# A change to a kernel

A Trainium2 kernel in raw Bass. Each change is traced through the code before it is run; then its result is given, and at the end why.

## The kernel

This version passes the check below. Parts that the changes do not touch are left out, as marked.

~~~python
from contextlib import ExitStack
import concourse.bass as bass
from concourse import mybir
F32 = mybir.dt.float32
ALU = mybir.AluOpType
ACT = mybir.ActivationFunctionType
AX = mybir.AxisListType
P = 128
class Turn:
    def __init__(self, bank, full, free, turn):
        self.bank, self.full, self.free = bank, full, free
        self.before, self.after = turn, turn + 1
class Banks:
    def __init__(self, banks, fulls, frees):
        self.places = list(zip(banks, fulls, frees))
        self.taken, self.at = 0, {}
    def take(self, name):
        turn, b = divmod(self.taken, len(self.places))
        self.taken += 1
        self.at[name] = Turn(*self.places[b], turn)
        return self.at[name]
class Passed:
    def __init__(self, eng):
        self.eng, self.values = eng, {}
    def wait_ge(self, sem, value):
        if self.values.get(id(sem), 0) < value:
            self.eng.wait_ge(sem, value)
            self.values[id(sem)] = value
class Steps:
    def __init__(self, gen, steps, first, final):
        self.gen, self.steps, self.first, self.final, self.done = gen, steps, first, final, 0
    def at(self, moment):
        if not self.first <= moment <= self.final:
            return
        upto = (moment - self.first + 1) * self.steps // (self.final - self.first + 1)
        while self.done < upto:
            next(self.gen, None)
            self.done += 1
        if moment == self.final:
            for _ in self.gen:
                pass
class Halves:
    def __init__(self, gen, count, first, final):
        self.gen, self.count, self.first, self.final, self.done = gen, count, first, final, 0
    def at(self, moment):
        while self.done < self.count and self.done * (self.final - self.first) < self.count * (moment - self.first):
            next(self.gen)
            self.done += 1
    def rest(self):
        while self.done < self.count:
            next(self.gen)
            self.done += 1
def build(nc, d, out):
    NB, T, H = d["L0_attn_x"].shape
    INNER = d["L0_attn_W_dt"].shape[0]
    NS = d["L0_attn_A_log"].shape[1]
    E, I, _ = d["L0_ffn_gate_proj"].shape
    NMOD = 6
    TT, HK, DK = T // P, H // P, INNER // P
    BC = 2 * NS
    NGRP, GRP = 4, E // 4
    EPS = 1e-5
    NEG, TAKEN = -3.0e38, 1.0e38
    NEAR = 2e-38
    NU = 2 * NS
    NG = NB * NU
    RING, AHEAD = 5, 2
    SUMS, LATER = 4, NS // 2 - 2
    B_RING, C_RING, W_RING = 4, 3, 2
    B_LEAD, C_LEAD = 3, 2
    HB = 2
    FAR = 1e30
    SLOWEST = 1e-25
    MOE_RING = 2
    EXPERTS_AT = (38, 131)
    EP = E // 2
    LAST_EXPERTS_AT = (37, 136)
    HALVES = 4 * (E + 1)
    EARLY = 4
    ACT_LAG, DVE_LAG, POOL_LAG, SP_LAG = 1, 2, 3, 2
    TAIL = 14
    HT = T // 2
    W2 = 2 * H
    ROUTE_V = 18
    assert I == P and DK == 4 and TT * H == 2 * T
    ctx = ExitStack()
    with ctx:
        def sb(name, shape, dt=F32):
            return ctx.enter_context(nc.sbuf_tensor(name, shape, dt))
        def sem(name):
            return ctx.enter_context(nc.semaphore(name))
# ... lines 92 to 110 left out
        xt = sb("xt", [P, 2, TT, H])
# ... lines 112 to 114 left out
        ga_row = sb("ga_row", [P, H])
        gb_row = sb("gb_row", [P, H])
        mod_col = sb("mod_col", [P, 2 * HK])
        xb = sb("xb", [P, DK + 2, T])
# ... lines 119 to 132 left out
        w_all = sb("w_all", [P, W_RING, 2, HT])
        sums = sb("sums", [P, TT])
        squares = sb("squares", [P, TT])
        nmean = sb("nmean", [P, TT])
# ... lines 137 to 158 left out
        wmod = ring[:, 0:2 * NMOD * H].rearrange("p (k n) -> p k n", k=2)
        stage = [xt[:, q, :, :].rearrange("p t h -> p (t h)") for q in range(2)] + [
            act[:, :, :, :].rearrange("p r j t -> p (r j t)")]
        c_t = dtx[:, 0, 0:2 * NB].rearrange("p (k b) -> p k b", k=2)
# ... lines 163 to 167 left out
        mbank = ctx.enter_context(nc.psum_tensor("mbank", [P, T], F32))
        hbank = [ctx.enter_context(nc.psum_tensor(f"hbank{k}", [P, 2, T], F32)) for k in range(HB)]
        wbank = [ctx.enter_context(nc.psum_tensor(f"wbank{k}", [P, T], F32)) for k in range(3)]
        mod_dram = nc.dram_tensor("mod_scratch", (NB, NMOD * H), F32, kind="Internal").ap()
        bc_dram = nc.dram_tensor("bc_scratch", (NB, BC, T), F32, kind="Internal").ap()
        w_dram = nc.dram_tensor("w_scratch", (NB, E, T), F32, kind="Internal").ap()
        weights_in, mod_w_in, stage_in = sem("weights_in"), sem("mod_w_in"), [sem(f"stage{k}_in") for k in range(3)]
        x_in, res_in, mods_in = sem("x_in"), sem("res_in"), sem("mods_in")
        ga_in, gb_in, cols_in = sem("ga_in"), sem("gb_in"), sem("cols_in")
        mod_out, row_out = sem("mod_out"), sem("row_out")
        consts = sem("consts")
        scaled_w, a_exp, c_act, c_dve, mod_act, mod_dve = (
            sem(n) for n in ("scaled_w", "a_exp", "c_act", "c_dve", "mod_act", "mod_dve"))
        norm_a, norm_p, normed, conv_act, conv_v, silu_act = (
            sem(n) for n in ("norm_a", "norm_p", "normed", "conv_act", "conv_v", "silu_act"))
        soft_act, dtx_made, dt_cut = sem("soft_act"), sem("dtx_made"), sem("dt_cut")
        gate_act, bc_made, bc_out, w_made, w_stored = (
            sem(n) for n in ("gate_act", "bc_made", "bc_out", "w_made", "w_stored"))
        b_in, c_in = [sem(f"b{k}_in") for k in range(B_RING)], [sem(f"c{k}_in") for k in range(C_RING)]
        w_loaded = [sem(f"w{k}_loaded") for k in range(W_RING)]
        proj_v, route_v, route_act = sem("proj_v"), sem("route_v"), sem("route_act")
        rnorm_a, rnorm_p, rnormed = sem("rnorm_a"), sem("rnorm_p"), sem("rnormed")
        driven, decayed, scanned, c_scaled, added = (
            sem(n) for n in ("driven", "decayed", "scanned", "c_scaled", "added"))
        summed = [sem(f"summed{k}") for k in range(2)]
        etanhed, weighted, down_done, moe_v, moe_out = (
            sem(n) for n in ("etanhed", "weighted", "down_done", "moe_v", "moe_out"))
        work = Banks(wbank, [sem(f"work{k}_full") for k in range(3)], [sem(f"work{k}_free") for k in range(3)])
        chunks = []
        for q in range(0, E, 4):
            chunks.append((d["L0_ffn_gate_proj"][q:q + 4].rearrange("e i h -> i e h"), gate_t[:, q:q + 4, :, :], False))
            chunks.append((d["L0_ffn_up_proj"][q:q + 4].rearrange("e i h -> i e h"), up_t[:, q:q + 4, :, :], False))
            chunks.append((d["L0_ffn_down_proj"][q:q + 4].rearrange("e (k h) i -> h e k i", h=P),
                           down_t[:, q:q + 4, :], True))
        stage_loads = [4 if split else 1 for _, _, split in chunks]
        def staged(n):
            return 16 * sum(stage_loads[k] for k in range(n % 3, n + 1, 3))
        def x1_ready(need, row):
            for h in range(2):
                t = work.at["proj", row, h]
                need.wait_ge(t.free, t.after)
        def xb_ready(need, row):
            t = work.at["conv", row, DK - 1]
            need.wait_ge(t.free, t.after)
        def unit_freed(need, g):
            p, u = divmod(g, NS)
            if u < 4:
                need.wait_ge(added, 2 * p + u // 2 + 1)
            else:
                need.wait_ge(summed[u % 2], 16 * (LATER * p + (u - 4) // 2 + 1))
        def xb_at(row, q):
            return q if q < 2 else 2 + (q - 2) + 2 * (row % 2)
        def streams(slot, stage):
            behind, coming = slot - 1, slot + 1
            plan = [] if slot else [("chunks", 0, 2 * (len(chunks) - EARLY), 4, 40)]
            if behind >= 0:
                plan += [("mix1", behind, 4, 6, 9), ("load_res", behind, 1, 12, 12), ("load_gb", behind, 1, 55, 58),
                         ("project", behind, 4, 13, 18), ("stats", behind, 5, 20, 26),
                         ("turn", behind, 4, 28, 28), ("pick", behind, 5, 30, 32), ("weigh", behind, 2, 36, 37)]
            plan += [("step_sizes1", slot, 9, 1, 7), ("load_ga", slot, 1, 44, 54), ("gates", slot, 9, 34, 42),
                     ("mix0", slot, 4, 54, 62)]
            if coming < NB:
                plan += [("load_x", coming, 1, 25, 31), ("norms", coming, 12, 31, 45), ("turn_in", coming, 2, 54, 55),
                         ("silu_first", coming, 6, 57, 60), ("silu_last", coming, 6, 61, 65),
                         ("rows_bc", coming, 3, 81, 83),
                         ("step_sizes0", coming, 9, 73, 81)]
            return [Steps(stage[name](row), n, first, final) for name, row, n, first, final in plan if name in stage]
        def first_row(stage, begun=None):
            for name in ("load_x", "norms", "turn_in", "silu_first", "silu_last", "rows_bc", "step_sizes0"):
                if name in stage:
                    for _ in begun if begun and name == "norms" else stage[name](0):
                        pass
        def last_streams(stage):
            last = NB - 1
            plan = [("load_res", last, 1, 7, 13), ("mix1", last, 4, 5, 5), ("project", last, 4, 6, 6),
                    ("stats", last, 5, 6, 8), ("turn", last, 4, 12, 13), ("load_gb", last, 1, 14, 26),
                    ("pick", last, 5, 11, 11), ("weigh", last, 2, 24, 25)]
            return [Steps(stage[name](row), n, first, final) for name, row, n, first, final in plan if name in stage]
        def experts_of(row, gen):
            return Halves(gen(row), HALVES, *EXPERTS_AT) if 0 <= row < NB else None
        def experts_at(older, young, moment):
            if older:
                older.at(moment + 3 * NU)
            if young:
                young.at(moment)
        SMALL_LOADS = [(c_t[:, k, :], d["L0_c"][:, k * P:(k + 1) * P].rearrange("b p -> p b")) for k in range(2)]
        SMALL_LOADS += [(wmod, d["L0_wmod"].rearrange("(k p) n -> p k n", p=P))]
        N_MOD_LOADS = len(SMALL_LOADS)
        SMALL_LOADS += [(w_in[:, :, :], d["L0_attn_W_in"].rearrange("(k p) n -> p k n", p=P)),
                        (w_dt[:, :, :], d["L0_attn_W_dt"].rearrange("(k p) n -> p k n", p=P))]
        SMALL_LOADS += [(w_bc[:, :, 0:NS], d["L0_attn_W_B"].rearrange("(k p) n -> p k n", p=P)),
# ... lines 259 to 264 left out
        SMALL_LOADS += [(dst[:, :], d["L0_attn_" + src].rearrange("(k p) -> p k", p=P))
                        for dst, src in ((conv_b, "conv_b"), (b_dt, "b_dt"), (d_par, "D_param"),
                                         (n_scale, "norm_scale"), (n_bias, "norm_bias"))]
        SMALL_LOADS += [(choice_bias[:, :], d["L0_ffn_e_bias"].rearrange("(a e) -> a e", a=1).to_broadcast([P, E]))]
        N_LOADS = len(SMALL_LOADS) - N_MOD_LOADS
        ctx.enter_context(nc.allow_non_contiguous_dma(reason="small vectors onto partitions"))
        block = ctx.enter_context(nc.Block())
        @block.tensor
        def _(eng):
            need = Passed(eng)
            def fill(name):
                t = work.take(name)
                if t.before:
                    need.wait_ge(t.free, t.before)
                return t
            def transposes(name, src, width, full):
                t = work.at[name]
                for q in range(TT):
                    m = eng.transpose(t.bank[0:width, q * P:(q + 1) * P], src(q), ident[:, :])
                m.then_inc(full, 1)
            def turn_in(row):
                for k in range(HK):
                    t = fill(("xn", row, k))
                    need.wait_ge(normed, 2 * row + 2)
                    transposes(("xn", row, k), lambda q: z2[:, q, k * P:(k + 1) * P], P, t.full)
                    yield
            def silu_inputs(row, pair):
                xn = work.at["xn", row, HK - 1]
                for q in (2 * pair, 2 * pair + 1):
                    t = fill(("conv", row, q))
                    need.wait_ge(xn.free, xn.after)
                    for k in range(HK):
                        m = eng.matmul(t.bank[:, :], w_in[:, k, q * P:(q + 1) * P], xn_t[:, k, :],
                                       start=k == 0, stop=k == HK - 1)
                    m.then_inc(t.full, 1)
                    yield
                    yield
                    yield
            def step_sizes(row, pair):
                for m_ in (2 * pair, 2 * pair + 1):
                    t = fill(("dt", row, m_))
                    xb_ready(need, row)
                    for k in range(DK):
                        m = eng.matmul(t.bank[:, :], w_dt[:, k, m_ * P:(m_ + 1) * P], xb[:, xb_at(row, k), :],
                                       start=k == 0, stop=k == DK - 1)
                    m.then_inc(t.full, 1)
                    yield
                    yield
                    yield
            def rows_bc(row):
                t = fill(("bc", row))
                xb_ready(need, row)
                for k in range(DK):
                    m = eng.matmul(t.bank[0:BC, :], w_bc[:, k, :], xb[:, xb_at(row, k), :], start=k == 0,
                                   stop=k == DK - 1)
                m.then_inc(t.full, 1)
                yield
                yield
                yield
            def gates(row):
                xn = work.at["xn", row, HK - 1]
                for q in range(DK):
                    t = fill(("gate", row, q))
                    need.wait_ge(xn.free, xn.after)
                    for k in range(HK):
                        m = eng.matmul(t.bank[:, :], w_in[:, k, (DK + q) * P:(DK + q + 1) * P], xn_t[:, k, :],
                                       start=k == 0, stop=k == HK - 1)
                    m.then_inc(t.full, 1)
                    yield
                    yield
            def project(row):
                for h in range(2):
                    t = fill(("proj", row, h))
# ... lines 338 to 348 left out
                    yield
            def turn(row):
                for k in range(HK):
                    t = fill(("h2", row, k))
# ... lines 353 to 365 left out
            def weigh(row):
                t = fill(("w", row))
                need.wait_ge(route_v, ROUTE_V * (row + 1))
                transposes(("w", row), lambda q: w_tok[:, q, :], E, t.full)
                yield
                yield
            def turn_chunks():
                for n in range(len(chunks)):
                    for half in range(2):
                        t = fill(("turned", n, half))
                        need.wait_ge(stage_in[n % 3], staged(n))
                        for c in range(4):
                            m = eng.transpose(t.bank[:, c * P:(c + 1) * P],
                                              stage[n % 3][:, (4 * half + c) * P:(4 * half + c + 1) * P], ident[:, :])
                        m.then_inc(t.full, 1)
                        yield
            def experts(row):
# ... lines 383 to 386 left out
                for s in range(E + 1):
# ... lines 388 to 399 left out
                    for j in range(2):
                        if s:
                            h, first = divmod(s - 1, EP)
                            e = 2 * first + j
                            need.wait_ge(weighted, n)
                            if e == 0 and 2 * row + h:
                                need.wait_ge(moe_out, 2 * row + h)
                            for u in range(TT // 2):
                                m = eng.matmul(mbank[:, u * H:(u + 1) * H],
                                               act[:, (n - 1) % MOE_RING, j, u * P:(u + 1) * P], down_t[:, e, :],
                                               start=(e == 0 and u == 0), stop=(e == E - 1), skip_group_check=True)
                            if j:
                                m.then_inc(down_done, 1)
                        yield
            def mix(row, pair):
# ... lines 415 to 463 left out
        def _(eng):
            need = Passed(eng)
            def silu_inputs(row, pair):
                for q in (2 * pair, 2 * pair + 1):
# ... lines 468 to 470 left out
                    eng.scalar_tensor_tensor(out=cv[:, 1:T], in0=t.bank[:, 0:T - 1], scalar=conv_w[:, q, 0:1],
                                             in1=cv[:, 1:T], op0=ALU.mult, op1=ALU.add).then_inc(conv_v, 1)
                    need.wait_ge(conv_v, 2 * n - 1)
                    eng.scalar_tensor_tensor(out=cv[:, 0:T - 1], in0=t.bank[:, 1:T], scalar=conv_w[:, q, 2:3],
                                             in1=cv[:, 0:T - 1], op0=ALU.mult, op1=ALU.add).then_inc(conv_v, 1)
                    yield
                    yield
# ... lines 478 to 484 left out
            def step_sizes(row, q):
                for m_ in (2 * q, 2 * q + 1):
                    t = work.at["dt", row, m_]
                    yield
                    need.wait_ge(soft_act, 4 * (DK * row + m_ + 1))
                    eng.tensor_tensor(dt[:, m_, :], dt[:, m_, :], t.bank[:, :], ALU.add).then_inc(t.free, 1)
                    yield
                    yield
            def gates(row):
                for q in range(DK):
                    t = work.at["gate", row, q]
                    need.wait_ge(gate_act, DK * row + q + 1)
                    eng.scalar_tensor_tensor(out=gz[:, q, :], in0=gz[:, q, :], scalar=1.0, in1=t.bank[:, :],
                                             op0=ALU.add, op1=ALU.mult).then_inc(t.free, 1)
                    yield
                    yield
            def project(row):
                for h in range(2):
                    t, n = work.at["proj", row, h], 2 * row + h + 1
# ... lines 504 to 511 left out
                    eng.tensor_tensor(xt[:, row % 2, tiles, :], rows, xt[:, row % 2, tiles, :],
                                      ALU.add).then_inc(t.free, 1)
                    yield
                    yield
            def pick(row):
# ... lines 517 to 521 left out
                eng.scalar_tensor_tensor(out=r_ch[:, :, :], in0=tanhs, scalar=0.5, in1=bias, op0=ALU.mult,
                                         op1=ALU.add).then_inc(route_v, 1)
                eng.tensor_scalar(r_s[:, :, :], tanhs, 1.0, None, ALU.add).then_inc(route_v, 1)
                need.wait_ge(route_v, at + 2)
                eng.scalar_tensor_tensor(out=tanhs, in0=tanhs, scalar=0.5, in1=bias, op0=ALU.mult,
                                         op1=ALU.add).then_inc(route_v, 1)
                members = r_ch[:, :, :].rearrange("p t (g m) -> p (t g) m", m=GRP)
                banked = t.bank[:, 0:TT * E].rearrange("p (g m) -> p g m", m=GRP)
                g_bank, cnt = t.bank[:, 160:176], t.bank[:, 176:192]
                before = t.bank[:, 192:256].rearrange("p (t j i) -> p t j i", t=TT, j=NGRP)
                need.wait_ge(route_v, at + 3)
                eng.tensor_tensor(r_two[:, :, 0:3], banked[:, :, 0:3], members[:, :, 1:4], ALU.add).then_inc(route_v, 1)
                eng.tensor_tensor(r_two[:, :, 3:5], banked[:, :, 0:2], members[:, :, 2:4], ALU.add).then_inc(route_v, 1)
                eng.tensor_tensor(r_two[:, :, 5:6], banked[:, :, 0:1], members[:, :, 3:4], ALU.add).then_inc(route_v, 1)
                need.wait_ge(route_v, at + 6)
                eng.tensor_reduce(r_g[:, :], r_two[:, :, :], AX.X, ALU.max).then_inc(route_v, 1)
# ... lines 538 to 540 left out
                g = r_g[:, :].rearrange("p (t g) -> p t g", g=NGRP)
                this = g.rearrange("p t (g a) -> p t g a", a=1).to_broadcast([P, TT, NGRP, NGRP])
                other = g_bank.rearrange("p (t g) -> p t g", g=NGRP).rearrange("p t (a g) -> p t a g", a=1).to_broadcast([P, TT, NGRP, NGRP])
                low = lower[:, :, :].rearrange("p (a j) i -> p a j i", a=1).to_broadcast([P, TT, NGRP, NGRP])
                need.wait_ge(route_v, at + 5)
                eng.tensor_tensor(before, other, this, ALU.subtract).then_inc(route_v, 1)
# ... lines 547 to 549 left out
                eng.tensor_reduce(cnt, before.rearrange("p t j i -> p (t j) i"), AX.X,
                                  ALU.add).then_inc(route_v, 1)
                need.wait_ge(route_v, at + 8)
                eng.scalar_tensor_tensor(
                    out=r_tmp[:, :, 0:E].rearrange("p t (g m) -> p t g m", m=GRP),
                    in0=cnt.rearrange("p (t g a) -> p t g a", t=TT, a=1).to_broadcast([P, TT, NGRP, GRP]),
                    scalar=1.5, in1=members.rearrange("p (t g) m -> p t g m", t=TT), op0=ALU.is_lt,
                    op1=ALU.mult).then_inc(t.free, 1)
# ... lines 558 to 572 left out
                need.wait_ge(route_v, at + 13)
                eng.tensor_reduce(r_den[:, :], r_w[:, :, :], AX.X, ALU.add).then_inc(route_v, 1)
                need.wait_ge(route_v, at + 14)
                eng.reciprocal(r_rec[:, :], r_den[:, :]).then_inc(route_v, 1)
                need.wait_ge(route_v, at + 15)
                eng.tensor_tensor(w_tok[:, :, :], r_w[:, :, 0:E], r_rec[:, :].rearrange(
                    "p (t a) -> p t a", a=1).to_broadcast([P, TT, E]), ALU.mult).then_inc(route_v, 1)
                assert at + 16 == ROUTE_V * (row + 1)
                yield
            def experts(row):
                for s in range(E + 1):
                    n = E * row + s
                    a = act[:, n % MOE_RING, :, :].rearrange("p j t -> p (j t)")
                    if s < E:
                        t = work.at["gates2", row, s]
                        need.wait_ge(etanhed, n + 1)
                        eng.scalar_tensor_tensor(out=a, in0=etanh[:, :], scalar=1.0, in1=t.bank[:, :], op0=ALU.add,
                                                 op1=ALU.mult).then_inc(t.free, 1)
                    yield
                    if s < E:
                        g, t = t, work.at["ups2", row, s]
                        need.wait_ge(t.full, t.after)
                        need.wait_ge(g.free, g.after)
                        eng.tensor_tensor(a, a, t.bank[:, :], ALU.mult).then_inc(t.free, 1)
                    yield
                    yield
                    if s in (EP, E):
                        h = s // EP - 1
                        tiles = slice(h * TT // 2, (h + 1) * TT // 2)
                        need.wait_ge(down_done, n)
                        need.wait_ge(gb_in, 16 * (row + 1))
                        sums = mbank[:, :].rearrange("p (t h) -> p t h", h=H)
                        eng.tensor_tensor(sums, sums, gb_row[:, :].rearrange("p (a h) -> p a h", a=1).to_broadcast(
                            [P, TT // 2, H]), ALU.mult).then_inc(moe_v, 1)
                        need.wait_ge(moe_v, 2 * row + h + 1)
                        eng.tensor_tensor(xt[:, row % 2, tiles, :], sums, xt[:, row % 2, tiles, :],
                                          ALU.add).then_inc(moe_out, 1)
                    yield
            def scan(g):
                need.wait_ge(driven, g + 1)
                need.wait_ge(decayed, 2 * g + 2)
                h = hbank[g % HB][:, :, :].rearrange("p a t -> p (a t)")
                eng.tensor_tensor_scan(h, h, unit[:, g % RING, :, :].rearrange("p a t -> p (a t)"), 0.0, ALU.mult,
                                       ALU.add).then_inc(scanned, 1)
            def times_c(g):
                s = g % C_RING
                need.wait_ge(c_in[s], 16 * (g // C_RING + 1))
                need.wait_ge(scanned, g + 1)
                eng.tensor_tensor(unit[:, g % RING, :, :], hbank[g % HB][:, :, :],
                                  c_bc[:, s:s + 1, :].to_broadcast([P, 2, T]), ALU.mult).then_inc(c_scaled, 1)
            def mix(row, pair):
                for q in (2 * pair, 2 * pair + 1):
                    t = work.at["y", row, q]
                    need.wait_ge(t.full, t.after)
                    eng.tensor_tensor(gz[:, q, :], gz[:, q, :], t.bank[:, :], ALU.mult).then_inc(t.free, 1)
                    yield
                    yield
            def turn_chunks():
                for n, (_, dst, split) in enumerate(chunks):
                    yield
                    t = work.at["turned", n, 1]
                    o = dst[:, 2:4, :].rearrange("p e h -> p (e h)") if split else dst[:, 2:4, :, :].rearrange(
                        "p e k i -> p (e k i)")
                    need.wait_ge(t.full, t.after)
                    eng.tensor_scalar(o, t.bank[:, :], 0.5 if split else 1.0, None, ALU.mult).then_inc(t.free, 1)
                    yield
            need.wait_ge(c_act, 1)
            eng.scalar_tensor_tensor(out=c_si, in0=c_th, scalar=1.0, in1=c_t, op0=ALU.add,
                                     op1=ALU.mult).then_inc(c_dve, 1)
            need.wait_ge(c_dve, 1)
# ... lines 643 to 650 left out
            for q in (1, 4):
                eng.tensor_scalar(modr[:, q * H:(q + 1) * H], modr[:, q * H:(q + 1) * H], 1.0, None, ALU.add)
            for n, q in enumerate((2, 5)):
                row = modr[:, q * H:(q + 1) * H]
# ... lines 655 to 657 left out
                need.wait_ge(mod_dve, 3 * n + 2)
                eng.scalar_tensor_tensor(out=row, in0=gsgn, scalar=-1.0, in1=gabs, op0=ALU.add,
                                         op1=ALU.mult).then_inc(mod_dve, 1)
            need.wait_ge(weights_in, 16 * N_LOADS)
            eng.tensor_scalar(conv_w[:, :, :], conv_w[:, :, :], 0.5, None, ALU.mult).then_inc(scaled_w, 1)
            eng.tensor_scalar(conv_b[:, :], conv_b[:, :], 0.5, None, ALU.mult).then_inc(scaled_w, 1)
            eng.tensor_scalar(w_out[:, :, :], w_out[:, :, :], 0.5, None, ALU.mult).then_inc(scaled_w, 1)
            eng.tensor_scalar(choice_bias[:, :], choice_bias[:, :], 0.5, None, ALU.add).then_inc(scaled_w, 1)
            need.wait_ge(consts, 2)
            for m_ in range(DK):
# ... lines 668 to 672 left out
            for _ in range(2 * EARLY):
                next(turning)
            stage_of = {"silu_first": lambda r: silu_inputs(r, 0),
                        "silu_last": lambda r: silu_inputs(r, 1), "gates": gates,
                        "step_sizes0": lambda r: step_sizes(r, 0), "step_sizes1": lambda r: step_sizes(r, 1),
                        "mix0": lambda r: mix(r, 0), "mix1": lambda r: mix(r, 1),
                        "project": project, "pick": pick, "chunks": lambda r: turning}
            first_row(stage_of)
            older = None
            for slot in range(NB + 1):
                run = slot < NB
                beside = streams(slot, stage_of) if run else last_streams(stage_of)
                young = experts_of(slot - 1, experts) if run else Halves(
                    experts(NB - 1), HALVES, *LAST_EXPERTS_AT)
# ... lines 687 to 703 left out
        def _(eng):
            need = Passed(eng)
            def row_sums(src, out, done):
                for q in range(TT):
                    i = eng.activation(src[:, q, :], src[:, q, :], ACT.Identity, accum_out=out[:, q:q + 1])
                i.then_inc(done, 1)
            def row_squares(src, mean, out, done, at):
                for q in range(TT):
                    if q >= 2:
                        need.wait_ge(done, at + q - 1)
                    eng.activation(z2[:, q % 2, :], src[:, q, :], ACT.Square, bias=mean[:, q:q + 1],
                                   accum_out=out[:, q:q + 1]).then_inc(done, 1)
            def norm_apply(src, dst, scale, bias, done):
                for q in range(TT):
                    i = eng.activation(dst[:, q, :], src[:, q, :], ACT.Identity, bias=bias[:, q:q + 1],
                                       scale=scale[:, q:q + 1])
                i.then_inc(done, 1)
# ... lines 721 to 751 left out
            def turn_in(row):
                for k in range(HK):
                    t = work.at["xn", row, k]
                    need.wait_ge(t.full, t.after)
                    eng.activation(xn_t[:, k, :], t.bank[:, :], ACT.Identity, bias=n_bias[:, k:k + 1],
                                   scale=n_scale[:, k:k + 1]).then_inc(t.free, 1)
                    yield
# ... lines 759 to 773 left out
            def step_sizes(row, q):
                for m_ in (2 * q, 2 * q + 1):
# ... lines 776 to 788 left out
                    yield
            def rows_bc(row):
                t = work.at["bc", row]
                need.wait_ge(t.full, t.after)
                if row >= 2:
                    need.wait_ge(w_stored, 16 * (row - 1))
                elif row:
                    need.wait_ge(bc_out, 16 * row)
                eng.activation(rows_out[:, :], t.bank[0:BC, :], ACT.Copy).then_inc(t.free, 1)
                yield
                yield
                yield
            def gates(row):
                for q in range(DK):
                    t = work.at["gate", row, q]
                    need.wait_ge(t.full, t.after)
                    if row:
                        p = work.at["proj", row - 1, 1]
                        need.wait_ge(p.full, p.after)
                    eng.activation(gz[:, q, :], t.bank[:, :], ACT.Tanh, scale=0.5).then_inc(gate_act, 1)
                    yield
                    yield
            def stats(row):
                x1_ready(need, row)
                xb_ready(need, min(row + 1, NB - 1))
# ... lines 814 to 823 left out
                yield
            def turn(row):
                for k in range(HK):
                    t = work.at["h2", row, k]
# ... lines 828 to 841 left out
            def weigh(row):
                t = work.at["w", row]
                need.wait_ge(t.full, t.after)
                need.wait_ge(bc_out, 16 * (min(row + 1, NB - 1) + 1))
                eng.activation(rows_out[0:E, :], t.bank[0:E, :], ACT.Copy).then_inc(t.free, 1)
                yield
                yield
            def experts(row):
                for s in range(E + 1):
                    if s < E:
                        t = work.at["gates2", row, s]
                        need.wait_ge(t.full, t.after)
                        if E * row + s:
                            used = work.at["gates2", *divmod(E * row + s - 1, E)]
                            need.wait_ge(used.free, used.after)
                        eng.activation(etanh[:, :], t.bank[:, :], ACT.Tanh, scale=0.5).then_inc(etanhed, 1)
                    for _ in range(4):
                        yield
            def decay(i):
                g, a = i // 2, i % 2
                q, n = g % NU // NS, g % NS
                need.wait_ge(dt_cut, g // NS + 1)
                if g >= HB:
                    need.wait_ge(c_scaled, g - HB + 1)
                eng.activation(hbank[g % HB][:, a, :], dt[:, 2 * q + a, :], ACT.Exp,
                               scale=a_neg[:, 2 * q + a, n:n + 1]).then_inc(decayed, 1)
            def turn_chunks():
                for n, (_, dst, split) in enumerate(chunks):
                    t = work.at["turned", n, 0]
                    o = dst[:, 0:2, :].rearrange("p e h -> p (e h)") if split else dst[:, 0:2, :, :].rearrange(
                        "p e k i -> p (e k i)")
                    need.wait_ge(t.full, t.after)
                    eng.activation(o, t.bank[:, :], ACT.Copy, scale=0.5 if split else 1.0).then_inc(t.free, 1)
                    yield
                    yield
# ... lines 877 to 921 left out
        def _(eng):
            need = Passed(eng)
            def row_means(total, mean, made):
                eng.tensor_scalar(mean[:, :], total[:, :], -1.0 / H, None, ALU.mult).then_inc(made[0], 1)
            def row_scales(total, var_eps, mean, scale, bias, made):
                eng.tensor_scalar(var_eps[:, :], total[:, :], 1.0 / H, EPS, ALU.mult, ALU.add).then_inc(made[0], 1)
                need.wait_ge(made[0], made[1] + 1)
                eng.tensor_tensor(scale[:, :], var_eps[:, :], minus_half[:, :], ALU.pow).then_inc(made[0], 1)
                need.wait_ge(made[0], made[1] + 2)
                eng.tensor_tensor(bias[:, :], mean[:, :], scale[:, :], ALU.mult).then_inc(made[0], 1)
            def norms(row):
                need.wait_ge(norm_a, 10 * row + 1)
                row_means(sums, nmean, (norm_p, 10 * row))
                yield
                yield
# ... lines 937 to 942 left out
                h = ht[:, row % 2, :, :]
                eng.tensor_tensor(h, h, mod_row[:, 1:2, :].to_broadcast([P, TT, H]), ALU.mult).then_inc(norm_p, 1)
                need.wait_ge(norm_p, 10 * row + 5)
                eng.tensor_tensor(h, h, mod_row[:, 0:1, :].to_broadcast([P, TT, H]), ALU.add).then_inc(norm_p, 1)
                yield
                yield
                yield
                need.wait_ge(norm_a, 10 * row + 6)
                row_means(sums, nmean, (norm_p, 10 * row + 6))
                yield
                yield
# ... lines 954 to 958 left out
            def step_sizes(row, q):
                pair = slice(2 * q, 2 * q + 2)
                for _ in range(8):
                    yield
# ... lines 963 to 970 left out
                yield
            def stats(row):
                need.wait_ge(rnorm_a, 5 * row + 1)
                row_means(sums2, nmean2, (rnorm_p, 4 * row))
                yield
                yield
                need.wait_ge(rnorm_a, 5 * row + 5)
                row_scales(squares2, ve2, nmean2, rstd2, shift2, (rnorm_p, 4 * row + 1))
                yield
                yield
                yield
            def experts(row):
                for s in range(E + 1):
                    yield
                    if s < E:
                        n, t = E * row + s, work.at["ups2", row, s]
                        a = act[:, n % MOE_RING, :, :]
                        need.wait_ge(t.free, t.after)
                        need.wait_ge(w_loaded[n % W_RING], 16 * (n // W_RING + 1))
                        eng.tensor_tensor(a, a, w_all[:, n % W_RING, :, :], ALU.mult).then_inc(weighted, 1)
                    yield
                    yield
                    yield
            def drive(g):
                row, q, s = g // NU, g % NU // NS, g % B_RING
                need.wait_ge(b_in[s], 16 * (g // B_RING + 1))
                need.wait_ge(dtx_made, 2 * row + q + 1)
                u = g - RING
                if u >= 0:
                    unit_freed(need, u)
                eng.tensor_tensor(unit[:, g % RING, :, :], dtx[:, 2 * q:2 * q + 2, :],
                                  b_bc[:, s:s + 1, :].to_broadcast([P, 2, T]), ALU.mult).then_inc(driven, 1)
            def add(g):
                p, u = divmod(g, NS)
                if u in (0, 2):
                    return
                need.wait_ge(c_scaled, g + 1)
                k = u // 2 if u < 4 else u % 2
                o = gsum[:, (2 * p + k) % SUMS, :, :]
                if u < 4:
# ... lines 1011 to 1014 left out
                    eng.tensor_tensor(o, unit[:, (g - 1) % RING, :, :], unit[:, g % RING, :, :],
                                      ALU.add).then_inc(added, 1)
                else:
                    if u < 6:
                        need.wait_ge(added, 2 * p + 2)
                    else:
                        need.wait_ge(summed[k], 16 * (LATER * p + (u - 6) // 2 + 1))
                    eng.dma_start(o, unit[:, g % RING, :, :], accum_op=ALU.add).then_inc(summed[k], 16)
            eng.memset(ident[:, :], 0.0).then_inc(consts, 1)
            need.wait_ge(consts, 1)
# ... lines 1025 to 1033 left out
            need.wait_ge(consts, 7)
            stage_of = {"norms": norms, "step_sizes0": lambda r: step_sizes(r, 0),
                        "step_sizes1": lambda r: step_sizes(r, 1), "stats": stats}
            first_row(stage_of)
            for g in range(AHEAD):
                drive(g)
            older = None
            for slot in range(NB + 1):
                run = slot < NB
                beside = streams(slot, stage_of) if run else last_streams(stage_of)
                young = experts_of(slot - 1, experts) if run else Halves(
                    experts(NB - 1), HALVES, *LAST_EXPERTS_AT)
                for k in range(NU if run else TAIL):
                    g = slot * NU + k
                    for part in range(3):
# ... lines 1049 to 1051 left out
                        if part == 1:
                            if g and (run or k == 0):
                                add(g - 1)
                        if part == 2 and g + AHEAD < NG:
                            drive(g + AHEAD)
# ... lines 1057 to 1063 left out
        def _(eng):
            need = Passed(eng)
            def load_x(row):
                if row >= 2:
                    t = work.at["proj", row - 2, 1]
                    need.wait_ge(t.full, t.after)
                if row:
                    eng.dma_start(ht[:, row % 2, :, :], d["L0_attn_x"][row].rearrange("(t p) h -> p t h", p=P)).then_inc(
                        x_in, 16)
                if row >= 2:
                    t = work.at["h2", row - 2, HK - 1]
                    need.wait_ge(t.full, t.after)
                elif row:
                    xb_ready(need, row - 1)
                eng.dma_start(conv[:, 1, :], mod_dram[row:row + 1, 0:2 * H].to_broadcast([P, 2 * H])).then_inc(
                    mods_in, 16)
                yield
            def load_res(row):
                if row >= 2:
                    need.wait_ge(row_out, 16 * (row - 1))
                else:
                    t = work.at["turned", len(chunks) - 1, 1]
                    need.wait_ge(t.full, t.after)
                eng.dma_start(xt[:, row % 2, :, :], d["L0_attn_x"][row].rearrange("(t p) h -> p t h", p=P)).then_inc(
                    res_in, 16)
                yield
            def load_ga(row):
                if row:
                    x1_ready(need, row - 1)
                eng.dma_start(ga_row[:, :], mod_dram[row:row + 1, 2 * H:3 * H].to_broadcast([P, H])).then_inc(ga_in, 16)
                yield
            def load_cols(row):
                if row:
                    t = work.at["h2", row - 1, HK - 1]
                    need.wait_ge(t.free, t.after)
                eng.dma_start(mod_col[:, :], mod_dram[row:row + 1, 3 * H:5 * H].rearrange(
                    "b (q p) -> p (b q)", p=P)).then_inc(cols_in, 16)
            def load_gb(row):
                if row:
                    need.wait_ge(moe_out, 2 * row)
                eng.dma_start(gb_row[:, :], mod_dram[row:row + 1, 5 * H:6 * H].to_broadcast([P, H])).then_inc(gb_in, 16)
                yield
            def rows_bc(row):
                yield
                t = work.at["bc", row]
                need.wait_ge(t.free, t.after)
                eng.dma_start(bc_dram[row], rows_out[:, :]).then_inc(bc_out, 16)
                yield
                yield
            def weigh(row):
                yield
                t = work.at["w", row]
                need.wait_ge(t.free, t.after)
                eng.dma_start(w_dram[row], rows_out[0:E, :]).then_inc(w_stored, 16)
                yield
            def load_b(g):
                need.wait_ge(bc_out, 16 * (g // NU + 1))
                if g >= B_RING:
                    need.wait_ge(driven, g - B_RING + 1)
                eng.dma_start(b_bc[:, g % B_RING, :], bc_dram[g // NU, g % NS:g % NS + 1, :].to_broadcast(
                    [P, T])).then_inc(b_in[g % B_RING], 16)
            def load_c(g):
                need.wait_ge(bc_out, 16 * (g // NU + 1))
                if g >= C_RING:
                    need.wait_ge(c_scaled, g - C_RING + 1)
                eng.dma_start(c_bc[:, g % C_RING, :], bc_dram[g // NU, NS + g % NS:NS + g % NS + 1, :].to_broadcast(
                    [P, T])).then_inc(c_in[g % C_RING], 16)
            def load_w(row, s):
                n, (h, first) = E * row + s, divmod(s, EP)
                need.wait_ge(w_stored, 16 * (row + 1))
                if n >= W_RING:
                    need.wait_ge(weighted, n - W_RING + 1)
                eng.dma_start(w_all[:, n % W_RING, :, :], w_dram[row:row + 1, 2 * first:2 * first + 2,
                                                                 h * HT:(h + 1) * HT].to_broadcast(
                    [P, 2, HT])).then_inc(w_loaded[n % W_RING], 16)
            def experts(row):
                for s in range(E + 1):
                    if s == 0:
                        load_w(row, 0)
                    if s < E - 1:
                        load_w(row, s + 1)
                    yield
                    yield
                    yield
                    if s == E:
                        need.wait_ge(moe_out, 2 * (row + 1))
                        eng.dma_start(out[row].rearrange("(t p) h -> p t h", p=P),
                                      xt[:, row % 2, :, :]).then_inc(row_out, 16)
                    yield
            def load_chunk(n):
                src, _, split = chunks[n]
                if n >= 3:
                    t = work.at["turned", n - 3, 1]
                    need.wait_ge(t.full, t.after)
                if split:
                    tgt = stage[n % 3].rearrange("p (e k i) -> p e k i", e=4, k=HK)
                    for q in range(4):
                        eng.dma_start(tgt[:, q], src[:, q]).then_inc(stage_in[n % 3], 16)
                else:
                    eng.dma_start(stage[n % 3].rearrange("p (e h) -> p e h", e=4), src).then_inc(stage_in[n % 3], 16)
            def turn_chunks():
                for n in range(len(chunks)):
                    yield
                    yield
                    if n + 3 < len(chunks):
                        load_chunk(n + 3)
            for dst, src in SMALL_LOADS[:N_MOD_LOADS]:
                eng.dma_start(dst, src).then_inc(mod_w_in, 16)
            eng.dma_start(ht[:, 0, :, :], d["L0_attn_x"][0].rearrange("(t p) h -> p t h", p=P)).then_inc(x_in, 16)
            for dst, src in SMALL_LOADS[N_MOD_LOADS:]:
                eng.dma_start(dst, src).then_inc(weights_in, 16)
            for n in range(3):
                load_chunk(n)
            need.wait_ge(mod_dve, 6)
            eng.dma_start(mod_dram, modr[:, 0:NMOD * H]).then_inc(mod_out, 16)
            turning = turn_chunks()
            for _ in range(2 * EARLY):
                next(turning)
            need.wait_ge(mod_out, 16)
            stage_of = {"load_x": load_x, "load_res": load_res, "load_ga": load_ga, "load_gb": load_gb, "rows_bc": rows_bc,
                        "weigh": weigh, "chunks": lambda r: turning}
            first_row({"load_x": load_x})
            first_row({"rows_bc": rows_bc})
            for g in range(B_LEAD):
                load_b(g)
            for g in range(C_LEAD):
                load_c(g)
            older = None
            for slot in range(NB):
                if slot:
                    load_cols(slot - 1)
                beside = streams(slot, stage_of)
                young = experts_of(slot - 1, experts)
                for moment in range(3 * NU):
                    g = slot * NU + moment // 3
                    if moment % 3 == 2 and g + B_LEAD < NG:
                        load_b(g + B_LEAD)
                    if moment % 3 == 2 and g + C_LEAD < NG:
                        load_c(g + C_LEAD)
                    experts_at(older, young, moment - SP_LAG)
                    for s in beside:
                        s.at(moment - SP_LAG)
                older = young
            load_cols(NB - 1)
            beside = last_streams(stage_of)
            young = Halves(experts(NB - 1), HALVES, *(at + 6 for at in LAST_EXPERTS_AT))
            for moment in range(3 * TAIL):
                experts_at(older, young, moment - SP_LAG)
                for s in beside:
                    s.at(moment - SP_LAG)
            older = young
            older.rest()
            need.wait_ge(row_out, 16 * NB)
_INS = ['L0_attn_x', 'L0_attn_norm_scale', 'L0_attn_norm_bias', 'L0_attn_W_in', 'L0_attn_conv_w', 'L0_attn_conv_b',
        'L0_attn_W_dt', 'L0_attn_b_dt', 'L0_attn_A_log', 'L0_attn_D_param', 'L0_attn_W_B', 'L0_attn_W_C',
        'L0_attn_W_out', 'L0_ffn_gate_weight', 'L0_ffn_e_bias', 'L0_ffn_gate_proj', 'L0_ffn_up_proj',
        'L0_ffn_down_proj', 'L0_c', 'L0_wmod']
def kernel(**inputs):
    import numpy as _np
    import concourse.bacc as _bacc
    from concourse import mybir as _mybir
    from concourse.bass_utils import run_bass_kernel_spmd as _run
    nc = _bacc.Bacc("TRN2", target_bir_lowering=False, num_devices=1)
    arrays, aps = {}, {}
    for name in _INS:
        a = _np.ascontiguousarray(inputs[name])
        arrays[f"in_{name}_dram"] = a
        aps[name] = nc.dram_tensor(f"in_{name}_dram", a.shape, _mybir.dt.from_np(a.dtype), kind="ExternalInput").ap()
    shape = inputs["L0_attn_x"].shape
    out = nc.dram_tensor("out_0_dram", shape, _mybir.dt.float32, kind="ExternalOutput").ap()
# ... lines 1234 to 1237 left out
~~~

## The check

Each version is built for the chip and then run in the instruction-level simulator with its race detector on. The run must end, and the outputs must be finite and agree with the reference within bounds. A version can fail by a data race, a semaphore race, a deadlock, NaN or inf, wrong values, a read of memory that it has not written, or a refusal by the build. The simulator fills memory that was never written with NaN and refuses most reads of bytes that still belong to an earlier tile.

## Change 1, to the kernel above

~~~diff
--- before.py
+++ after.py
@@ -190,8 +190,8 @@
         driven, decayed, scanned, c_scaled, added = (
             sem(n) for n in ("driven", "decayed", "scanned", "c_scaled", "added"))
         summed = [sem(f"summed{k}") for k in range(2)]
-        etanhed, weighted, down_done, moe_v, moe_out = (
-            sem(n) for n in ("etanhed", "weighted", "down_done", "moe_v", "moe_out"))
+        etanhed, weighted, down_done, moe_out, x1_out = (
+            sem(n) for n in ("etanhed", "weighted", "down_done", "moe_out", "x1_out"))
         work = Banks(wbank, [sem(f"work{k}_full") for k in range(3)], [sem(f"work{k}_free") for k in range(3)])
         chunks = []
         for q in range(0, E, 4):
@@ -222,7 +222,7 @@
             plan = [] if slot else [("chunks", 0, 2 * (len(chunks) - EARLY), 4, 40)]
             if behind >= 0:
                 plan += [("mix1", behind, 4, 6, 9), ("load_res", behind, 1, 12, 12), ("load_gb", behind, 1, 55, 58),
-                         ("project", behind, 4, 13, 18), ("stats", behind, 5, 20, 26),
+                         ("project", behind, 4, 13, 18), ("stats", behind, 5, 20, 26), ("store_x1", behind, 1, 27, 27),
                          ("turn", behind, 4, 28, 28), ("pick", behind, 5, 30, 32), ("weigh", behind, 2, 36, 37)]
             plan += [("step_sizes1", slot, 9, 1, 7), ("load_ga", slot, 1, 44, 54), ("gates", slot, 9, 34, 42),
                      ("mix0", slot, 4, 54, 62)]
@@ -240,7 +240,7 @@
         def last_streams(stage):
             last = NB - 1
             plan = [("load_res", last, 1, 7, 13), ("mix1", last, 4, 5, 5), ("project", last, 4, 6, 6),
-                    ("stats", last, 5, 6, 8), ("turn", last, 4, 12, 13), ("load_gb", last, 1, 14, 26),
+                    ("stats", last, 5, 6, 8), ("store_x1", last, 1, 11, 11), ("turn", last, 4, 12, 13), ("load_gb", last, 1, 14, 26),
                     ("pick", last, 5, 11, 11), ("weigh", last, 2, 24, 25)]
             return [Steps(stage[name](row), n, first, final) for name, row, n, first, final in plan if name in stage]
         def experts_of(row, gen):
@@ -602,11 +602,9 @@
                         need.wait_ge(down_done, n)
                         need.wait_ge(gb_in, 16 * (row + 1))
                         sums = mbank[:, :].rearrange("p (t h) -> p t h", h=H)
-                        eng.tensor_tensor(sums, sums, gb_row[:, :].rearrange("p (a h) -> p a h", a=1).to_broadcast(
-                            [P, TT // 2, H]), ALU.mult).then_inc(moe_v, 1)
-                        need.wait_ge(moe_v, 2 * row + h + 1)
-                        eng.tensor_tensor(xt[:, row % 2, tiles, :], sums, xt[:, row % 2, tiles, :],
-                                          ALU.add).then_inc(moe_out, 1)
+                        need.wait_ge(x1_out, 16 * (row + 1))
+                        eng.tensor_tensor(xt[:, row % 2, tiles, :], sums, gb_row[:, :].rearrange(
+                            "p (a h) -> p a h", a=1).to_broadcast([P, TT // 2, H]), ALU.mult).then_inc(moe_out, 1)
                     yield
             def scan(g):
                 need.wait_ge(driven, g + 1)
@@ -990,6 +988,13 @@
                         eng.tensor_tensor(a, a, w_all[:, n % W_RING, :, :], ALU.mult).then_inc(weighted, 1)
                     yield
                     yield
+                    for h in range(2):
+                        if s == (EP + 1, E)[h]:
+                            tiles = slice(h * TT // 2, (h + 1) * TT // 2)
+                            need.wait_ge(moe_out, 2 * row + h + 1)
+                            need.wait_ge(x1_out, 16 * (row + 1))
+                            eng.dma_start(out[row].rearrange("(t p) h -> p t h", p=P)[:, tiles, :],
+                                          xt[:, row % 2, tiles, :], accum_op=ALU.add).then_inc(row_out, 16)
                     yield
             def drive(g):
                 row, q, s = g // NU, g % NU // NS, g % B_RING
@@ -1080,7 +1085,7 @@
                 yield
             def load_res(row):
                 if row >= 2:
-                    need.wait_ge(row_out, 16 * (row - 1))
+                    need.wait_ge(row_out, 32 * (row - 1))
                 else:
                     t = work.at["turned", len(chunks) - 1, 1]
                     need.wait_ge(t.full, t.after)
@@ -1098,6 +1103,10 @@
                     need.wait_ge(t.free, t.after)
                 eng.dma_start(mod_col[:, :], mod_dram[row:row + 1, 3 * H:5 * H].rearrange(
                     "b (q p) -> p (b q)", p=P)).then_inc(cols_in, 16)
+            def store_x1(row):
+                x1_ready(need, row)
+                eng.dma_start(out[row].rearrange("(t p) h -> p t h", p=P), xt[:, row % 2, :, :]).then_inc(x1_out, 16)
+                yield
             def load_gb(row):
                 if row:
                     need.wait_ge(moe_out, 2 * row)
@@ -1145,10 +1154,6 @@
                     yield
                     yield
                     yield
-                    if s == E:
-                        need.wait_ge(moe_out, 2 * (row + 1))
-                        eng.dma_start(out[row].rearrange("(t p) h -> p t h", p=P),
-                                      xt[:, row % 2, :, :]).then_inc(row_out, 16)
                     yield
             def load_chunk(n):
                 src, _, split = chunks[n]
@@ -1180,7 +1185,7 @@
             for _ in range(2 * EARLY):
                 next(turning)
             need.wait_ge(mod_out, 16)
-            stage_of = {"load_x": load_x, "load_res": load_res, "load_ga": load_ga, "load_gb": load_gb, "rows_bc": rows_bc,
+            stage_of = {"load_x": load_x, "load_res": load_res, "load_ga": load_ga, "load_gb": load_gb, "store_x1": store_x1, "rows_bc": rows_bc,
                         "weigh": weigh, "chunks": lambda r: turning}
             first_row({"load_x": load_x})
             first_row({"rows_bc": rows_bc})
@@ -1213,7 +1218,7 @@
                     s.at(moment - SP_LAG)
             older = young
             older.rest()
-            need.wait_ge(row_out, 16 * NB)
+            need.wait_ge(row_out, 32 * NB)
 _INS = ['L0_attn_x', 'L0_attn_norm_scale', 'L0_attn_norm_bias', 'L0_attn_W_in', 'L0_attn_conv_w', 'L0_attn_conv_b',
         'L0_attn_W_dt', 'L0_attn_b_dt', 'L0_attn_A_log', 'L0_attn_D_param', 'L0_attn_W_B', 'L0_attn_W_C',
         'L0_attn_W_out', 'L0_ffn_gate_weight', 'L0_ffn_e_bias', 'L0_ffn_gate_proj', 'L0_ffn_up_proj',
~~~

### Trace

1. Hunks in order.
- Semaphores: `moe_v` goes; `x1_out` is added.
- `streams`: `("store_x1", behind, 1, 27, 27)` is added.
- `last_streams`: `("store_x1", last, 1, 11, 11)` is added.
- Vector `experts`: two instructions on `mbank` become one, writing `xt` = `sums` * `gb_row`, with a wait on `x1_out`.
- Pool `experts`: two accumulating DMAs of half a row into `out[row]`, on `row_out`.
- Sync: `load_res` waits 32*(row-1); `store_x1` copies `xt` to `out[row]`; the old store at `s == E` goes; the final wait becomes 32*NB.

2. Operands. The new Vector instruction reads `mbank` (PSUM) and `gb_row` (SBUF) and writes `xt` (SBUF), so only one tensor input is in PSUM. Both halves have the shape [P, 2, H]. The accumulating DMA is issued from Pool; the Trainium skill's DMA page ties accumulate to SWDGE, which is that queue. Nothing is illegal here.

3. Removed waits. `moe_v` ordered the multiply before the add in `mbank`; the multiply no longer writes `mbank`, so that wait has no work left. PE still waits `need.wait_ge(moe_out, 2 * row + h)` before it refills the bank, and `moe_out` now follows the only read of `mbank`. The old output wait on `moe_out` moves to Pool as `2 * row + h + 1`.

4. Does the accumulate meet `store_x1` in DRAM? Pool waits `need.wait_ge(x1_out, 16 * (row + 1))` first, so the full count of the plain store has arrived. Vector holds the same wait before overwriting `xt`, so the store has finished reading. The two accumulates of a row touch different token tiles, hence different bytes of `out`. The first two pairs are ordered, and the third shares no bytes.

5. The schedule on sync, ordinary slot. `load_res` has (12, 12), so it issues at stream moment 12; `store_x1` has (27, 27), so it issues at 27, fifteen moments later in program order. `store_x1` begins with `x1_ready`, which waits `t.free` of `("proj", row, 0)` and `("proj", row, 1)`. Those come from Vector's `project`, at 13 to 18. For row 0 in slot 1: load, project, store. No cycle.

6. The schedule on sync, last slot, where the order needs computing. `load_res` is `("load_res", last, 1, 7, 13)`: one step, first 7, final 13. `Steps.at` computes `upto = (moment - first + 1) * steps // (final - first + 1)`, with divisor 7.
- moment 7: 1 // 7 = 0
- moment 10: 4 // 7 = 0
- moment 11: 5 // 7 = 0
- moment 12: 6 // 7 = 0
- moment 13: 7 // 7 = 1, so `load_res(last)` runs here.
`store_x1` with (11, 11): at moment 11, 1 * 1 // 1 = 1, so it runs there. Sync calls `s.at(moment - SP_LAG)` with a lag of 2, so `store_x1` is emitted at loop moment 13 and `load_res` at 15. The list order does not matter, since the moments differ. Both lie within the loop: 3 * TAIL = 42.

7. Can `load_res(last)` have been issued elsewhere? In `streams` its row is `behind = slot - 1`, and sync runs slots 0 to NB-1, so the rows are 0 to NB-2. Row NB-1 is loaded only by `last_streams`. The first-row code calls only `load_x` and `rows_bc`. So there is one issue, after `store_x1`.

8. What does `store_x1(last)` wait for? `x1_ready` needs both `proj` banks of row NB-1 freed. The visible end of `project` is `eng.tensor_tensor(xt[:, row % 2, tiles, :], rows, xt[:, row % 2, tiles, :], ALU.add).then_inc(t.free, 1)`. It reads as residual the bytes that `load_res` writes under `res_in`. The wait itself lies in the left-out part of `project`. The residual needs some such wait in a passing version, and `res_in` is signalled only by `load_res`. Could an earlier load meet it? Row NB-1 needs its own count, one load per row; a smaller count would let stale `xt` through.

9. The cycle. Sync stands in `store_x1` waiting for the freed proj banks. Vector stands in `project(NB-1)` waiting for the residual load. That load is the next stream instruction on the sync queue, behind the wait. A queue does not pass over its own wait. `Passed` cannot have dropped it: the wait is on new turns of the banks, and those values cannot be reached before the project. The other engines stop in turn, for `stats` on ACT needs `x1_ready` as well. The hang does not depend on timing.

10. Remaining places: `row_out`. `load_res(2)` waits 32, meant for the two row-0 accumulates. With `s == EP + 1` taken on Pool in slot 2, the first accumulate of row 1 can already be in flight, and Pool has no wait on `row_out` that orders it after row 0's second. The skill's DMA page says a shared semaphore can be filled by a later DMA. Where NB is at least 3 that is a possible semaphore race. NB is not printed.

11. Also `row_sums` writes `src` in place on ACT. If `stats` passes it `xt`, as `x1_ready` suggests, `store_x1` reads `xt` without waiting on `rnorm_a`. Its calls are left out (lines 814 to 823), and sync's `c_scaled` waits may partly order it, so this stays open.

12. Weighing. The inverted order of `store_x1` and `load_res` in the last slot stops every schedule; the `row_out` sharing and the in-place sums are possible race reports that depend on unprinted sizes and lines. The forecast is a hang in the last row's project stage.

Verdict before the run: it deadlocks (chance of passing: 4 in 100).

### Result

The version failed with a data race.

~~~text
RaceCondition: Single-core race (core 0)
READ(xt) without proper synchronization with prior op WRITE(xt) which is Activation instruction #205, but this READ is only synchronized with Activation instructions through #204. The current op is SDMA packets on HWDGE queue of SP (qSPDynamicHW) engines 0,1,2,3,4,5,6,7,8,9,10,11,12,13,14,15 (#141 on engine 0).
Prior Instruction I-12538 : ACT Activation wait:S[work1_free]>=20 out=[dt.float32@xt_set:[[2048, 128], [1, 256]], dt.float32@sums2_set:[[4, 128], [1, 1]]] in=[dt.float32@xt_set:[[2048, 128], [1, 256]], 0, 1, 0] func=ActivationFunctionType.Identity 
Current Instruction I-20643 :  SP DMACopy wait:S[work1_free]>=20 out=[dt.float32@out_0_dram_set:[[256, 128], [32768, 4], [1, 256]]] in=[dt.float32@xt_set:[[2048, 128], [256, 4], [1, 256]]] queue=qSPDynamicHW mode=Copy oob_is_err=True cce_op=AluOpType.bypass single_packet=False ant_dge_precooked=True  update:S[x1_out]+=16
~~~

## Trying a fix

Step 11 found it: Activation #205 writes `xt` and `sums2`, while SP I-20643 reads `xt` synchronized only through #204; both wait `work1_free`>=20. `store_x1` needs `rnorm_a` at 5*row+1. Steps 6 and 9 name a further slip and step 10 a possible one, mended too: the last-row order and the shared `row_out`.

~~~diff
--- before.py
+++ after.py
@@ -241,5 +241,5 @@
             last = NB - 1
             plan = [("load_res", last, 1, 7, 13), ("mix1", last, 4, 5, 5), ("project", last, 4, 6, 6),
-                    ("stats", last, 5, 6, 8), ("store_x1", last, 1, 11, 11), ("turn", last, 4, 12, 13), ("load_gb", last, 1, 14, 26),
+                    ("stats", last, 5, 6, 8), ("store_x1", last, 1, 14, 14), ("turn", last, 4, 12, 13), ("load_gb", last, 1, 14, 26),
                     ("pick", last, 5, 11, 11), ("weigh", last, 2, 24, 25)]
             return [Steps(stage[name](row), n, first, final) for name, row, n, first, final in plan if name in stage]
@@ -993,4 +993,5 @@
                             tiles = slice(h * TT // 2, (h + 1) * TT // 2)
                             need.wait_ge(moe_out, 2 * row + h + 1)
+                            need.wait_ge(row_out, 16 * (2 * row + h))
                             need.wait_ge(x1_out, 16 * (row + 1))
                             eng.dma_start(out[row].rearrange("(t p) h -> p t h", p=P)[:, tiles, :],
@@ -1106,4 +1107,5 @@
             def store_x1(row):
                 x1_ready(need, row)
+                need.wait_ge(rnorm_a, 5 * row + 1)
                 eng.dma_start(out[row].rearrange("(t p) h -> p t h", p=P), xt[:, row % 2, :, :]).then_inc(x1_out, 16)
                 yield
~~~

The store now follows the in-place sums, whose one increment Pool counts as 5*row+1. In the tail it comes at moment 14, after `load_res` at 13, so the cycle is gone. Each accumulate waits for all earlier ones, so no later increment can fill a smaller `row_out` wait. The remaining risk lies in left-out lines: another write to `xt`, or an end of the Pool program that leaves expert steps unissued. Both look unlikely. Chance of passing: 84 in 100.

The patched version passed the check.

The run confirms that the patched version passes; it was not run on a chip. No run tested the move to (14, 14) or the `row_out` wait alone, so neither is proven. The `rnorm_a` wait cures the reported race and keeps the early store. The patch gives up any overlap of an accumulate with the one before it. Within a row that order is more than needed: a wait at `h == 0` would do. The kept `x1_ready` looks redundant beside `rnorm_a`.

## Why change 1 failed

The rule comes from the message: a DMA read must be synchronized with the last engine write of its bytes, and a wait that both the writer and the reader hold orders neither against the other. Stream moments 20 to 26 and 27 set only program positions on two engines. In the kernel before the change, the store waited `moe_out` at `2 * (row + 1)`, which follows routing and so `stats`.

Chip harm is unclear. Identity with scale 1 and bias 0 rewrites nearly the same values (the Trainium skill's ScalarE page gives a budget of 1 ULP), and what a read beside such a write returns was not run.

The trace in hindsight. Step 11 had the pair ("`store_x1` reads `xt` without waiting on `rnorm_a`") and left it open because `c_scaled` waits "may partly order it". Printed lines pointed on: `row_sums` always writes `src`, `stats` waits `x1_ready`, and Pool's `stats` uses the sums after `rnorm_a` reaches `5 * row + 1`. Step 4 checked Vector's overwrite of `xt` only.

Step 12 ranked badly: the hang of steps 6 to 9 sits in the last slot, and ordinary rows reach the race earlier. The hang is likely real, but it rests on a `res_in` wait in left-out lines of `project`, and no run reached it.

Step 10's shared `row_out` could matter only where a row 2 exists, which is not printed. The patched version orders the accumulates, but no run showed a race there.

To carry over. When a store of a buffer is moved earlier, list every engine that writes the buffer and is not already ordered before the new wait, including helpers that write their source in place for an accumulator. Order the store after the last write whose bytes it must carry, and order every later write after the store.
